# A change to a kernel

A Trainium2 kernel in raw Bass. Each change is traced through the code before it is run; then its result is given, and at the end why.

## The inputs

From the reference program:

~~~python
kernel_name = 'mk_macaron_d1_jaxref_r8_1c05da'
_drawn_inputs = setup_inputs
def setup_inputs(seed: int=0):
    np.random.seed(seed)
    _w = jnp.asarray
    def _L0_attn_setup():
        import jax, jax.numpy as jnp
        import numpy as np
        LR = 0.001
        def _mlp(params, h):
            W1, b1, W2, b2 = params
            return jax.nn.silu(h @ W1 + b1) @ W2 + b2
        key = jax.random.key(seed)
        ks = jax.random.split(key, 6)
        B, S, D = (8, 256, 128)
        sc = 1.0 / np.sqrt(D)
        x = jax.random.normal(ks[0], (B, S, D), dtype=jnp.float32)
        W_Q = jax.random.normal(ks[1], (D, D), dtype=jnp.float32) * sc
        W_KV = jax.random.normal(ks[2], (D, 2 * D), dtype=jnp.float32) * sc
        W1 = jax.random.normal(ks[3], (D, D), dtype=jnp.float32) * sc
        b1 = jnp.zeros((D,), dtype=jnp.float32)
        W2 = jax.random.normal(ks[4], (D, D), dtype=jnp.float32) * sc
        b2 = jnp.zeros((D,), dtype=jnp.float32)
        return {'x': x, 'W_Q': W_Q, 'W_KV': W_KV, 'W1': W1, 'b1': b1, 'W2': W2, 'b2': b2}
    _L0_attn_in = _L0_attn_setup()
    def _L0_ffn_setup():
        import jax, jax.numpy as jnp
        import numpy as np
        TOP_K = 2
        def _mlp(x, w_fc, w_proj):
            return jnp.square(jax.nn.relu(x @ w_fc.T)) @ w_proj.T
        key = jax.random.key(seed)
        ks = jax.random.split(key, 6)
        B, S, D, E = (4, 256, 128, 8)
        d_ff = 4 * D
        x = jax.random.normal(ks[0], (B, S, D), dtype=jnp.float32)
        router_w = jax.random.normal(ks[1], (E, D), dtype=jnp.float32) * 0.02
        w_fc = jax.random.normal(ks[2], (E, d_ff, D), dtype=jnp.float32) * 0.02
        w_proj = jax.random.normal(ks[3], (E, D, d_ff), dtype=jnp.float32) * 0.02
        shared_fc = jax.random.normal(ks[4], (d_ff, D), dtype=jnp.float32) * 0.02
        shared_proj = jax.random.normal(ks[5], (D, d_ff), dtype=jnp.float32) * 0.02
        return {'x': x, 'router_w': router_w, 'w_fc': w_fc, 'w_proj': w_proj, 'shared_fc': shared_fc, 'shared_proj': shared_proj}
    _L0_ffn_in = _L0_ffn_setup()
    _d = {'L0_attn_x': _L0_attn_in['x'], 'L0_attn_W_Q': _L0_attn_in['W_Q'], 'L0_attn_W_KV': _L0_attn_in['W_KV'], 'L0_attn_W1': _L0_attn_in['W1'], 'L0_attn_b1': _L0_attn_in['b1'], 'L0_attn_W2': _L0_attn_in['W2'], 'L0_attn_b2': _L0_attn_in['b2'], 'L0_ffn_router_w': _L0_ffn_in['router_w'], 'L0_ffn_w_fc': _L0_ffn_in['w_fc'], 'L0_ffn_w_proj': _L0_ffn_in['w_proj'], 'L0_ffn_shared_fc': _L0_ffn_in['shared_fc'], 'L0_ffn_shared_proj': _L0_ffn_in['shared_proj']}
    _x0 = _d['L0_attn_x']
    _d['L0_attn_x'] = jax.random.normal(jax.random.fold_in(jax.random.key(seed), 1), (2, 1024, 128), dtype=_x0.dtype)
    del _x0
    return _d
def setup_inputs(seed=0):
    import zlib
    import numpy as np
    out = dict(_drawn_inputs(seed))
    spreads = {'L0_attn_b1': (0.0, 0.1), 'L0_attn_b2': (0.0, 0.1)}
    factors = {'L0_attn_W_KV': 4.576,
     'L0_ffn_router_w': 3.979,
     'L0_ffn_w_fc': 3.785,
     'L0_ffn_w_proj': 3.454}
    for name, (base, spread) in spreads.items():
        noise = np.random.default_rng([zlib.crc32(name.encode()), seed]).standard_normal(out[name].shape)
        drawn = base * np.exp(spread * noise) if base else spread * noise
        out[name] = jnp.asarray(drawn.astype(out[name].dtype))
    for name, factor in factors.items():
        out[name] = (out[name] * factor).astype(out[name].dtype)
    return out
~~~

## The kernel

This version passes the check below. Parts that the changes do not touch are left out, as marked.

~~~python
from contextlib import ExitStack
from dataclasses import dataclass, field
from typing import Any
import concourse.bass as bass
from concourse import mybir
ALU = mybir.AluOpType
ACT = mybir.ActivationFunctionType
AX = mybir.AxisListType
F32 = mybir.dt.float32
F32R = mybir.dt.float32r
I32 = mybir.dt.int32
U32 = mybir.dt.uint32
P = 128
B = 2
S = 1024
T = B * S
STEPS = P // B
NBLK = T // P
GRP = 4
NG = NBLK // GRP
COLS = GRP * P
E = 8
TOPK = 2
FJ = 4
F = FJ * P
NS = NBLK
NT = T * TOPK // P + E - 1
NTILES = NS + NT
NQ = (NT + GRP - 1) // GRP
ROW = P + 2
PAD_ROW = 1 << 20
PER_WORD = 8
NWORDS = (NT + PER_WORD - 1) // PER_WORD
YBUFS = 4
NLOADS = 3
PER_LOAD = (E + 1) // NLOADS
AHEAD = 3
ROUNDS = 3
FIRST_AHEAD = 4
TOL = 3e-5
LR = 1e-3
GRAD = LR * 2.0 / (B * P)
EPS = 1e-5
# ... lines 44 to 93 left out
def mk_macaron(nc, x, wq, wkv, w1, b1, w2, w2t, b2, router, experts, out):
    with ExitStack() as ctx:
        def sb(name, shape, dt=F32):
            return ctx.enter_context(nc.sbuf_tensor(name, shape, dt))
        def psum(name):
            return ctx.enter_context(nc.psum_tensor(name, [P, 512], F32))
        def sem(name):
            return ctx.enter_context(nc.semaphore(name))
        bank = [psum(f"bank{i}") for i in range(8)]
# ... lines 103 to 105 left out
        ln_t = sb("ln_t", [P, T])
        fc_parts = sb("fc_parts", [P, 2, E + 1, F], F32R)
        proj_w = sb("proj_w", [P, E + 1, F])
        stage = sb("stage", [P, (E + 1) * 2 * FJ * P])
# ... lines 110 to 134 left out
        logits = sb("logits", [P, NBLK, E])
        probs = sb("probs", [P, NBLK, E])
# ... lines 137 to 155 left out
        lnT_hi, lnT_lo = rounded[:, 0, :], rounded[:, 1, :]
# ... lines 157 to 189 left out
        slots_dram = [nc.dram_tensor(f"slots_dram{f}", (NT * P, ROW), F32) for f in range(2)]
        y_dram = nc.dram_tensor("y_dram", (TOPK * T, P), F32)
# ... lines 192 to 204 left out
        shifted_done = sem("shifted_done")
        exp_done = sem("exp_done")
        ln_copied = sem("ln_copied")
        lnT_hi_done = sem("lnT_hi_done")
        lnT_lo_done = sem("lnT_lo_done")
# ... lines 210 to 230 left out
        proj_in = sem("proj_in")
        w_hi_done = sem("w_hi_done")
        w_lo_done = sem("w_lo_done")
        outT_copied = sem("outT_copied")
        out_rows_done = sem("out_rows_done")
# ... lines 236 to 280 left out
        def chain_sems(name):
            return {n: sem(f"{name}_{n}") for n in (
                "h_done", "a_done", "th_done", "y_done", "t_done", "aa_mm", "aa_done", "rows_done", "e_done",
                "u_done", "slope_done", "da_done", "ee_mm", "ee_done", "et_done", "erows_done", "d_done")}
# ... lines 285 to 294 left out
        def dve_link(dve, ins, at):
            at[0] += 1
            ins.then_inc(dve_step, 1)
            dve.wait_ge(dve_step, at[0])
        def silu_rest(dst, pre, bias, gate):
            return nc.vector.scalar_tensor_tensor(dst, pre, bias, gate, ALU.add, ALU.mult)
        def col(block):
            return bass.ds(block * P, P)
        def rsqrt(dve, at, n):
            X, Y, Z = rs_x[:, 0:n], rs_y[:, 0:n], rs_t[:, 0:n]
            dve_link(dve, nc.vector.tensor_scalar(Z.bitcast(I32), X.bitcast(I32), 1, None, ALU.logical_shift_right), at)
            dve_link(dve, nc.vector.tensor_scalar(Y.bitcast(I32), Z.bitcast(I32), -1.0, float(0x5F3759DF),
                                                  ALU.mult, ALU.add), at)
            for _ in range(3):
                dve_link(dve, nc.vector.tensor_tensor(Z, X, Y, ALU.mult), at)
                dve_link(dve, nc.vector.scalar_tensor_tensor(Z, Z, -0.5, Y, ALU.mult, ALU.mult), at)
                dve_link(dve, nc.vector.scalar_tensor_tensor(Y, Z, 1.5, Y, ALU.add, ALU.mult), at)
        def norm_stats(dve, at, g):
            for b in range(g * GRP, (g + 1) * GRP):
                last = nc.vector.bn_stats(stats[:, b, :], res[:, b, :])
            at[0] += 1
            last.then_inc(dve_step, 1)
            return at[0]
        def norm_moments(dve, at, g, stats_there):
            dve.wait_ge(dve_step, stats_there)
            for b in range(g * GRP, (g + 1) * GRP):
                last = nc.vector.bn_aggr(mv[:, b, :], stats[:, b, :])
            at[0] += 1
            last.then_inc(dve_step, 1)
        def normalise(dve, at):
            dve.wait_ge(dve_step, at[0])
            dve_link(dve, nc.vector.tensor_scalar(rs_x[:, 0:NBLK], mv[:, :, 1], EPS, None, ALU.add), at)
            rsqrt(dve, at, NBLK)
            for b in range(NBLK):
                nc.vector.tensor_scalar(ln[:, b, :], res[:, b, :], mv[:, b, 0:1], rs_y[:, b:b + 1],
                                        ALU.subtract, ALU.mult).then_inc(ln_done, 1)
        def route(dve, at, f):
            n3 = [P, NBLK, E]
            dve.wait_ge(logits_done, f + 1)
            dve_link(dve, nc.vector.tensor_copy(logits[:], bank[6][:, 0:NBLK * E]
                                                .rearrange("p (b e) -> p b e", e=E)), at)
            dve_link(dve, nc.vector.tensor_reduce(stat1[:], logits[:], AX.X, ALU.max), at)
            nc.vector.tensor_tensor(logits[:], logits[:], stat1[:].unsqueeze(2).to_broadcast(n3),
                                    ALU.subtract).then_inc(shifted_done, 1)
            dve.wait_ge(exp_done, f + 1)
            dve_link(dve, nc.vector.tensor_reduce(stat1[:], probs[:], AX.X, ALU.add), at)
            dve_link(dve, nc.vector.reciprocal(stat2[:], stat1[:]), at)
            dve_link(dve, nc.vector.tensor_tensor(probs[:], probs[:], stat2[:].unsqueeze(2).to_broadcast(n3),
                                                  ALU.mult), at)
            for b in range(NBLK):
                last = nc.vector.max(top[:, b, :], probs[:, b, :])
            dve_link(dve, last, at)
            for b in range(NBLK):
                last = nc.vector.max_index(topi[:, b, :], top[:, b, :], probs[:, b, :])
            dve_link(dve, last, at)
            dve_link(dve, nc.vector.tensor_copy(topif[:], topi[:, :, 0:TOPK]), at)
# ... lines 351 to 371 left out
            flat = upto[:].rearrange("p e b -> p (e b)")
            dve_link(dve, nc.vector.tensor_tensor(flat, flat, in_block, ALU.subtract), at)
            dve_link(dve, nc.vector.tensor_tensor(flat, flat, before, ALU.add), at)
            dve_link(dve, nc.vector.tensor_tensor(n_tiles[:], end_tile[:], n_tiles[:], ALU.subtract), at)
            dve_link(dve, nc.vector.scalar_tensor_tensor(place[:], n_tiles[:].unsqueeze(2).to_broadcast(eb), float(P),
                                                         upto[:], ALU.mult, ALU.add), at)
# ... lines 378 to 393 left out
        def add_out_rows(dve, g):
            dve.wait_ge(out_rows_done, g + 1)
            r = res[:].rearrange("p b d -> p (b d)")[:, g * COLS:(g + 1) * COLS]
            return nc.vector.tensor_tensor(r, r, bank[5][:], ALU.add).then_inc(res_done, 1)
        def tiles_of_buf(n):
            return (NT - n + YBUFS - 1) // YBUFS
        def load_params(eng, done):
            for dst, src in ((w1_sb, w1), (w2_sb, w2), (w2t_sb, w2t), (b1_sb, b1.rearrange("(p a) -> p a", a=1)),
                             (b2_sb, b2.rearrange("(p a) -> p a", a=1))):
                eng.dma_start(dst[:], src).then_inc(done, 16)
        def pe_ln_columns(pe, r, g):
            if g >= 2:
                if r == 1:
                    pe.wait_ge(lnT_copied, NG + g - 1)
                else:
                    pe.wait_ge(lnT_hi_done, r // 2 * NG + g - 1)
            pe.wait_ge(ln_done, r * NBLK + (g + 1) * GRP)
            for b in range(GRP):
                last = nc.tensor.transpose(bank[g % 2][:, b * P:(b + 1) * P], ln[:, g * GRP + b, :], ident[:])
            last.then_inc(lnT_done, 1)
        def pe_route(pe, f):
            for g in range(NG + 1):
                if g < NG:
                    pe_ln_columns(pe, 2 * f, g)
                if g:
                    pe.wait_ge(lnT_copied, 2 * f * NG + g)
                    for b in range((g - 1) * GRP, g * GRP):
                        last = nc.tensor.matmul(bank[6][:, b * E:(b + 1) * E], ln_t[:, b * P:(b + 1) * P],
                                                router_sb[:], start=True, stop=True)
            last.then_inc(logits_done, 1)
# ... lines 424 to 428 left out
        def tile_q(i):
            return (i - NS) // GRP
        def tile_cols(i):
            return slice((i - NS) % GRP * P, ((i - NS) % GRP + 1) * P)
        def pe_tiles(pe, f):
            n0 = f * NTILES
            def transposed(q):
                pe.wait_ge(tiles_in[q], 16 * (f + 1))
                n = f * NQ + q
                if n >= 2:
                    pe.wait_ge(tileT_lo_done, n - 1)
                for t in range(q * GRP, min((q + 1) * GRP, NT)):
                    last = nc.tensor.transpose(bank[6 + q % 2][:, t % GRP * P:(t % GRP + 1) * P], tiles[:, t, 0:P],
                                               ident[:])
                last.then_inc(tileT_done, 1)
            def fc(i, k):
                if i < NS:
                    pe.wait_ge(lnT_lo_done, f * NG + i // GRP + 1)
                    x_hi, x_lo = (x[:, i * P:(i + 1) * P] for x in (lnT_hi, lnT_lo))
                else:
                    pe.wait_ge(tileT_lo_done, f * NQ + tile_q(i) + 1)
                    x_hi, x_lo = (x[:, tile_q(i) % 2, tile_cols(i)] for x in (tileT_hi, tileT_lo))
                if f == 0 and i in (0, NS):
                    pe.wait_ge(w_lo_done, E + 1 if i else 1)
                    pe.wait_ge(proj_in, 16)
                if n0 + i >= 2:
                    pe.wait_ge(sq_done, n0 + i - 1)
                wide = bank[i % 2][:]
                nc.tensor.matmul(wide, x_hi, fc_parts[:, 0, k, :], start=True, stop=False)
                nc.tensor.matmul(wide, x_hi, fc_parts[:, 1, k, :], start=False, stop=False)
                nc.tensor.matmul(wide, x_lo, fc_parts[:, 0, k, :], start=False, stop=True).then_inc(fc_done, 1)
            def squares_transposed(i):
                pe.wait_ge(sq_done, n0 + i + 1)
                if n0 + i >= 2:
                    pe.wait_ge(hidT_done, n0 + i - 1)
                for j in range(FJ):
                    last = nc.tensor.transpose(bank[2 + i % 2][:, j * P:(j + 1) * P],
                                               sq[:, i % 2, j * P:(j + 1) * P], ident[:])
                last.then_inc(sqT_done, 1)
            def project(i, k):
                pe.wait_ge(hidT_done, n0 + i + 1)
                if n0 + i >= 2:
                    pe.wait_ge(y_made, n0 + i - 1)
                for j in range(FJ):
                    f_cols = slice(j * P, (j + 1) * P)
                    last = nc.tensor.matmul(bank[4 + i % 2][:, 0:P], hid_t[:, i % 2, f_cols], proj_w[:, k, f_cols],
                                            start=j == 0, stop=j == FJ - 1)
                last.then_inc(proj_done, 1)
            experts = {i: 0 for i in range(NS)}
            for i in range(NTILES + 2):
                if i == NS // 2:
                    pe.wait_ge(words_done, f + 1)
                    packed = [pe.value_load(words[0:1, n:n + 1], min_val=0, max_val=(1 << 24) - 1)
                              for n in range(NWORDS)]
                    for t in range(NT):
                        experts[NS + t] = bass.ds(((packed[t // PER_WORD] >> (3 * (t % PER_WORD))) & 7) + 1, 1)
                if i < NTILES:
                    fc(i, experts[i])
                if 1 <= i <= NTILES:
                    squares_transposed(i - 1)
                if i >= 2:
                    project(i - 2, experts[i - 2])
                if (i + 3 - NS) % GRP == 0 and 0 <= tile_q(i + 3) < NQ:
                    transposed(tile_q(i + 3))
        def pe_out_rows(pe, g):
            pe.wait_ge(outT_copied, g + 1)
            if g:
                pe.wait_ge(res_done, NG + g)
            for b in range(GRP):
                last = nc.tensor.transpose(bank[5][:, b * P:(b + 1) * P], q_out[:, g % 2, b * P:(b + 1) * P], ident[:])
            last.then_inc(out_rows_done, 1)
        def act_ffn(act, f):
            for g in range(NG):
                act_ln_columns(act, 2 * f, g)
                nc.scalar.copy(lnT_hi[:, g * COLS:(g + 1) * COLS], bank[g % 2][:]).then_inc(lnT_hi_done, 1)
            if f == 0:
                for k in range(E + 1):
                    if k % PER_LOAD == 0:
                        act.wait_ge(w_in[k // PER_LOAD], 16)
                    nc.scalar.copy(fc_parts[:, 0, k, :], stage[:, k * F:(k + 1) * F]).then_inc(w_hi_done, 1)
            for g in range(NG):
                nc.scalar.copy(rows[:, 1, g * GRP:(g + 1) * GRP, 0:P], ln[:, g * GRP:(g + 1) * GRP, :])\
                  .then_inc(ln_copied, 1)
            act.wait_ge(shifted_done, f + 1)
            nc.scalar.activation(probs[:], logits[:], ACT.Exp).then_inc(exp_done, 1)
            act_tiles(act, f)
        def act_ln_columns(act, r, g):
            act.wait_ge(lnT_done, r * NG + g + 1)
            nc.scalar.copy(ln_t[:, g * COLS:(g + 1) * COLS], bank[g % 2][:]).then_inc(lnT_copied, 1)
        def act_tiles(act, f):
            n0 = f * NTILES
            def transposed(q):
                act.wait_ge(tileT_done, f * NQ + q + 1)
                if q >= 2:
                    act.wait_ge(fc_done, n0 + NS + (q - 1) * GRP)
                n = min(GRP, NT - q * GRP) * P
                nc.scalar.copy(tileT_hi[:, q % 2, 0:n], bank[6 + q % 2][:, 0:n]).then_inc(tileT_hi_done, 1)
            def rectified(i):
                act.wait_ge(fc_done, n0 + i + 1)
                if n0 + i >= 2:
                    act.wait_ge(sq_done, n0 + i - 1)
                nc.scalar.activation(relu[:, i % 2, :], bank[i % 2][:], ACT.Relu).then_inc(relu_done, 1)
            def hidden(i):
                act.wait_ge(sqT_done, n0 + i + 1)
                if n0 + i >= 2:
                    act.wait_ge(proj_done, n0 + i - 1)
                nc.scalar.copy(hid_t[:, i % 2, :], bank[2 + i % 2][:]).then_inc(hidT_done, 1)
            def weighted(i):
                t = i - NS
                act.wait_ge(proj_done, n0 + i + 1)
                n = f * tiles_of_buf(t % YBUFS) + t // YBUFS
                if n:
                    act.wait_ge(y_stored[t % YBUFS], 16 * n)
                nc.scalar.mul(y_out[:, t % YBUFS, :], bank[4 + i % 2][:, 0:P], tiles[:, t, P + 1:P + 2])\
                  .then_inc(y_made, 1)
            for i in range(NTILES + 2):
                if i < NTILES:
                    rectified(i)
                if 1 <= i <= NTILES:
                    hidden(i - 1)
                if i - 2 >= NS:
                    weighted(i - 2)
                if (i + 3 - NS) % GRP == 0 and 0 <= tile_q(i + 3) < NQ:
                    transposed(tile_q(i + 3))
        def pe_keys(pe):
            for g in range(NG + 2):
                if g < NG:
                    pe_ln_columns(pe, 1, g)
                if 1 <= g <= NG:
                    u = g - 1
                    cols = slice(u * COLS, (u + 1) * COLS)
                    pe.wait_ge(lnT_copied, NG + u + 1)
                    for done, w, out_bank in ((kcol_done, wkv_sb[:, 0:P], 2), (vcol_done, wkv_sb[:, P:2 * P], 3),
                                              (qcol_done, wq_sb[:], 4)):
                        if u:
                            pe.wait_ge(done, u)
                        nc.tensor.matmul(bank[out_bank][:], w, ln_t[:, cols], start=True,
                                         stop=True).then_inc(kv_mm_done, 1)
                if g >= 2:
# ... lines 568 to 580 left out
        def act_keys(act):
            for g in range(NG + 2):
                if g < NG:
                    act_ln_columns(act, 1, g)
                if 1 <= g <= NG:
                    u = g - 1
                    act.wait_ge(kv_mm_done, 3 * u + 1)
                    nc.scalar.copy(k_t[:, u * COLS:(u + 1) * COLS], bank[2][:]).then_inc(kcol_done, 1)
                if g >= 2:
                    u = g - 2
                    act.wait_ge(kT_done, u + 1)
                    nc.scalar.copy(k_rows[:, u * GRP:(u + 1) * GRP, :].rearrange("p b d -> p (b d)"),
                                   bank[5][:]).then_inc(krows_copied, 1)
        def dve_keys(dve):
            for u in range(NG + 1):
                if u < NG:
                    cols = slice(u * COLS, (u + 1) * COLS)
                    dve.wait_ge(kv_mm_done, 3 * u + 2)
                    nc.vector.tensor_copy(v_t[:, cols], bank[3][:]).then_inc(vcol_done, 1)
                    dve.wait_ge(kv_mm_done, 3 * u + 3)
                    nc.vector.tensor_copy(q_t[:, cols], bank[4][:]).then_inc(qcol_done, 1)
                if u:
                    dve.wait_ge(kk_mm_done, u)
# ... lines 604 to 606 left out
        START_PARAMS = ("b1_half", "ahead_w1", "ahead_b1_half", "ahead_b1", "ahead_w2", "ahead_b2", "ahead_w2t")
        PARAMS = ("w1", "b1_half", "b1", "ahead_w1", "ahead_b1_half", "ahead_b1", "w2", "b2", "ahead_w2", "ahead_b2",
                  "w2t", "ahead_w2t")
        AHEAD_PARAMS = tuple(name for name in PARAMS if name.startswith("ahead"))
        def params_at(turn, name):
            if turn < 0:
                return START_PARAMS.index(name) + 1
            if turn == 0:
                return len(START_PARAMS) + AHEAD_PARAMS.index(name) + 1
            return len(START_PARAMS) + len(AHEAD_PARAMS) + (turn - 1) * len(PARAMS) + PARAMS.index(name) + 1
        def first_steps():
            steps = []
            for i in range(FIRST_AHEAD):
                to = 2 if i == FIRST_AHEAD - 1 else i % 2
                steps.append(Step(ahead, i, i, 0, to, steps[-1] if steps else None))
            return steps
        def turn_steps(turn):
            n = FIRST_AHEAD + AHEAD * turn
            earlier = Step(ahead, n - 1, n - 1, turn, 2)
            late, early = [], []
            for r in range(ROUNDS):
                late.append(Step(final, ROUNDS * turn + r, (ROUNDS - 1) * turn + r, turn, r,
                                 late[-1] if r else earlier, r < ROUNDS - 1))
                early.append(Step(ahead, n + r, n + r, turn + 1, r, early[-1] if r else None))
            return late, early if turn < NBLK - 1 else []
        def as_kind(step, ap):
            return ap.bitcast(F32) if step.chain is final and step.old.chain is ahead else ap
        def pe_h(pe, step, turn):
            x, old = step.chain, step.old
# ... lines 636 to 649 left out
        def pe_y(pe, step, turn):
# ... lines 651 to 660 left out
            pe.wait_ge(x.a_done, step.n + 1)
            if fresh and (x is ahead or turn):
                pe.wait_ge(params_done, params_at(turn, "ahead_w2" if x is ahead else "w2"))
            mm(x.y_bank, x.w2, x.a, start=old is None).then_inc(x.y_done, 1)
            if fresh and (x is ahead or turn):
                pe.wait_ge(params_done, params_at(turn, "ahead_w2t" if x is ahead else "w2t"))
            if step.n:
# ... lines 668 to 673 left out
        def pe_da(pe, step):
            x, old = step.chain, step.old
            if old is not None:
                pe.wait_ge(x.rows_done, step.n + 1)
                pe.wait_ge(old.chain.ee_done, old.m + 1)
                mm(x.d_bank, as_kind(step, old.chain.ee[:, old.to, :]), x.rows[:, 0:P], stop=False)
            pe.wait_ge(x.e_done, step.n + 1)
            mm(x.d_bank, x.e, x.w2t, start=old is None).then_inc(x.da_done, 1)
        def pe_products(pe, step):
            x = step.chain
            if step.products:
                mm(x.y_bank, x.e, x.e).then_inc(x.ee_mm, 1)
            pe.wait_ge(x.rows_done, step.n + 1)
            pe.wait_ge(x.u_done, step.n + 1)
            nc.tensor.transpose(x.t_bank[:, 2 * P:3 * P], x.e.bitcast(F32), ident[:]).then_inc(x.et_done, 1)
        def pe_update1(pe, step, done):
            x = step.chain
            d_now = x.ed[:, step.to, 1, :]
            pe.wait_ge(x.d_done, step.n + 1)
            mm(x.d_bank, k_rows[:, step.block, :], d_now.bitcast(F32))
            nc.tensor.matmul(x.d_bank[:, P:P + 2], d_now, x.rows[:, P:P + 2], start=True, stop=True).then_inc(done, 1)
        def pe_update2(pe, step, done):
            x = step.chain
            e_now = x.ed[:, step.to, 0, :]
            pe.wait_ge(x.erows_done, step.n + 1)
            mm(x.t_bank, x.rows[:, 0:P], e_now)
            nc.tensor.matmul(x.t_bank[:, P:2 * P + 2], e_now, x.rows[:], start=True, stop=True).then_inc(done, 1)
        def act_silu(act, step, turn):
            x = step.chain
            act.wait_ge(x.h_done, step.n + 1)
            if step.old is None or step.old.chain is not x:
                if x is final and turn == 0:
                    act.wait_ge(params_done, params_at(-1, "b1_half"))
                else:
                    act.wait_ge(params_done, params_at(turn, "ahead_b1" if x is ahead else "b1"))
            nc.scalar.activation(x.a, x.h_bank[:, 0:P], ACT.Silu, bias=x.b1).then_inc(x.a_done, 1)
            nc.scalar.activation(x.th, x.h_bank[:, 0:P], ACT.Tanh, bias=x.b1_half, scale=0.5).then_inc(x.th_done, 1)
        def act_rows(act, step):
            x = step.chain
            act.wait_ge(x.t_done, step.n + 1)
            nc.scalar.copy(x.rows[:, 0:P], x.t_bank[:, 0:P]).then_inc(x.rows_done, 1)
        def act_erows(act, step, turn):
            x = step.chain
            act.wait_ge(x.et_done, step.n + 1)
            if x is final and turn:
                if step.to == ROUNDS - 2:
                    act.wait_ge(gap_made, turn)
                elif step.to == ROUNDS - 1:
                    act.wait_ge(new_squared, turn + 1)
            nc.scalar.copy(x.ed[:, step.to, 0, :], x.t_bank[:, 2 * P:3 * P]).then_inc(x.erows_done, 1)
        def dve_e(dve, step, turn):
            x = step.chain
# ... lines 726 to 729 left out
            nc.vector.scalar_tensor_tensor(x.e, x.y_bank[:, 0:P], x.b2, v_t[:, col(step.block)], ALU.add,
                                           ALU.subtract).then_inc(x.e_done, 1)
            if step.products:
                dve.wait_ge(x.aa_mm, step.m + 1)
                nc.vector.scalar_tensor_tensor(x.aa[:, step.to, :], x.h_bank[:, 0:P], 1.0, mask, ALU.add,
                                               ALU.mult).then_inc(x.aa_done, 1)
            dve.wait_ge(x.rows_done, step.n + 1)
            nc.vector.scalar_tensor_tensor(x.u, x.rows[:, 0:P].bitcast(F32), 1.0, x.t_bank[:, P:2 * P], ALU.subtract,
                                           ALU.mult).then_inc(x.u_done, 1)
        def dve_d(dve, step):
            x = step.chain
            dve.wait_ge(x.da_done, step.n + 1)
            dve.wait_ge(x.slope_done, step.n + 1)
            nc.vector.scalar_tensor_tensor(x.ed[:, step.to, 1, :], x.slope, 1.0, x.d_bank[:, 0:P], ALU.subtract,
                                           ALU.mult).then_inc(x.d_done, 1)
        def dve_ee(dve, step):
            x = step.chain
            if step.products:
                dve.wait_ge(x.ee_mm, step.m + 1)
                nc.vector.tensor_tensor(x.ee[:, step.to, :], x.y_bank[:, 0:P], mask, ALU.mult).then_inc(x.ee_done, 1)
        def pool_slope(pool, step):
            x = step.chain
            pool.wait_ge(x.u_done, step.n + 1)
            nc.gpsimd.tensor_tensor(x.slope, x.u, x.rows[:, 0:P].bitcast(F32), ALU.subtract).then_inc(x.slope_done, 1)
        QY_BANK = (4, 6, 7, 0)
        def mm(out_bank, lhs_t, rhs, start=True, stop=True):
            return nc.tensor.matmul(out_bank[:, 0:P], lhs_t, rhs, start=start, stop=stop)
# ... lines 757 to 759 left out
        def _(sp):
# ... lines 761 to 764 left out
            for n in range(NLOADS):
                k = slice(n * PER_LOAD, (n + 1) * PER_LOAD)
                sp.dma_start(stage[:, n * PER_LOAD * F:(n + 1) * PER_LOAD * F].rearrange("p (k c) -> p k c", c=F),
                             experts[:, k, 0, :]).then_inc(w_in[n], 16)
            sp.dma_start(proj_w[:], experts[:, :, 1, :]).then_inc(proj_in, 16)
# ... lines 770 to 772 left out
            def fill(f):
                sp.dma_start(slots_dram[f].ap().rearrange("(t p) c -> p t c", p=P),
                             pad[:].unsqueeze(1).to_broadcast([P, NT, ROW])).then_inc(filled, 16)
            def sp_tiles(f):
                if f == 0:
                    sp.wait_ge(w_lo_done, E + 1)
                sp.wait_ge(scattered, 16 * TOPK * NBLK * (f + 1))
                by_slot = slots_dram[f].ap().rearrange("(t p) c -> p t c", p=P)
                for q in range(NQ):
                    t = slice(q * GRP, min((q + 1) * GRP, NT))
                    sp.dma_start(tiles[:, t, :], by_slot[:, t, :]).then_inc(tiles_in[q], 16)
                for n in range(YBUFS):
                    sp.wait_ge(y_stored[n], 16 * tiles_of_buf(n) * (f + 1))
                for g in range(NG):
                    for k in range(TOPK):
                        sp.dma_start(y_rows[:, k, g * COLS:(g + 1) * COLS].rearrange("p (b d) -> p b d", d=P),
                                     y_dram.ap()[k * T + g * COLS:k * T + (g + 1) * COLS, :]
                                     .rearrange("(b p) d -> p b d", p=P)).then_inc(y_in[g], 16)
            sp.wait_ge(consts_made, 2)
# ... lines 792 to 806 left out
        def _(pool):
# ... lines 808 to 818 left out
            nc.gpsimd.memset(ones[:], 1.0).then_inc(consts_made, 1)
            pool.wait_ge(consts_made, 1)
            nc.gpsimd.iota(iota_e[:], pattern=[[0, NBLK], [1, E]], base=0, channel_multiplier=0,
                           allow_small_or_imprecise_dtypes=True)
            nc.gpsimd.iota(fill_steps[:], pattern=[[0, E], [P, NBLK]], base=0, channel_multiplier=0,
                           allow_small_or_imprecise_dtypes=True)
            nc.gpsimd.iota(tile_no[:], pattern=[[1, NWORDS * PER_WORD]], base=0, channel_multiplier=0,
                           allow_small_or_imprecise_dtypes=True)
            for k in range(TOPK):
                nc.gpsimd.iota(rows[:, k, :, P].bitcast(I32), pattern=[[P, NBLK]], base=k * T, channel_multiplier=1)
            nc.gpsimd.memset(pad[:, P:P + 1].bitcast(I32), PAD_ROW)
            nc.gpsimd.memset(restart[:, :, 0], 0.0)
            nc.gpsimd.affine_select(out=earlier[:], in_=earlier[:], compare_op=ALU.is_gt, fill=0.0, base=0,
                                    pattern=[[1, P]], channel_multiplier=-1)
            nc.gpsimd.affine_select(out=ident[:], in_=ident[:], compare_op=ALU.not_equal, fill=1.0, base=0,
                                    pattern=[[-1, P]], channel_multiplier=1).then_inc(consts_made, 1)
            for b in range(B):
                h = slice(b * STEPS, (b + 1) * STEPS)
                pool.wait_ge(consts_made, 2 + b)
                nc.gpsimd.affine_select(out=nmask[h], in_=nmask[h], compare_op=ALU.is_gt, fill=0.0, base=0,
                                        pattern=[[0, B], [1, STEPS]], channel_multiplier=-1)
                nc.gpsimd.affine_select(out=kmask[h], in_=kmask[h], compare_op=ALU.is_gt, fill=0.0, base=0,
                                        pattern=[[0, B], [1, STEPS]], channel_multiplier=-1)
                nc.gpsimd.affine_select(out=rowmask[h], in_=rowmask[h], compare_op=ALU.not_equal, fill=1.0,
                                        base=0, pattern=[[-1, STEPS]], channel_multiplier=1)\
                  .then_inc(consts_made, 1)
            pool.wait_ge(consts_made, 2 + B)
            def pool_tiles(f):
                for g in range(NG):
                    cols = slice(g * COLS, (g + 1) * COLS)
                    pool.wait_ge(lnT_hi_done, f * NG + g + 1)
                    nc.gpsimd.tensor_tensor(lnT_lo[:, cols], ln_t[:, cols], lnT_hi[:, cols].bitcast(F32),
                                            ALU.subtract).then_inc(lnT_lo_done, 1)
                if f == 0:
                    for k in range(E + 1):
                        pool.wait_ge(w_hi_done, k + 1)
                        nc.gpsimd.tensor_tensor(fc_parts[:, 1, k, :], stage[:, k * F:(k + 1) * F],
                                                fc_parts[:, 0, k, :].bitcast(F32), ALU.subtract).then_inc(w_lo_done, 1)
                pool.wait_ge(filled, 16 * (f + 1))
                pool.wait_ge(slots_done, f + 1)
                pool.wait_ge(ln_copied, NG * (f + 1))
                for b in range(NBLK):
                    for k in range(TOPK):
                        n = k * NBLK + b
                        nc.gpsimd.indirect_dma_start(slots_dram[f].ap(),
                                                     bass.IndirectOffsetOnAxis(slots[:, n:n + 1], 0),
                                                     rows[:, k, b, :], None, bounds_check=NT * P - 1,
                                                     oob_is_err=False).then_inc(scattered, 16)
                for t in range(NT):
                    pool.wait_ge(y_made, f * NTILES + NS + t + 1)
                    nc.gpsimd.indirect_dma_start(y_dram.ap(),
                                                 bass.IndirectOffsetOnAxis(tiles[:, t, P:P + 1].bitcast(U32), 0),
                                                 y_out[:, t % YBUFS, :], None, bounds_check=TOPK * T - 1,
                                                 oob_is_err=False).then_inc(y_stored[t % YBUFS], 16)
            pool_tiles(0)
            pool.wait_ge(kcol_done, 1)
            nc.gpsimd.memset(squares[:], 0.0).then_inc(new_squared, 1)
            for g in range(NG):
                pool.wait_ge(kcol_done, g + 1)
                nc.gpsimd.tensor_copy(k_r[:, g * COLS:(g + 1) * COLS], k_t[:, g * COLS:(g + 1) * COLS])\
                  .then_inc(kr_done, 1)
                pool.wait_ge(kk_done, g + 1)
                nc.gpsimd.tensor_copy(kk_r[:, g * GRP:(g + 1) * GRP, :], kk[:, g * GRP:(g + 1) * GRP, :])\
                  .then_inc(kkr_done, 1)
            new = last_ed[:, ROUNDS - 1]
            def square_gap(turn):
                pool.wait_ge(gap_made, turn)
                nc.gpsimd.tensor_tensor(gap_sq, gap, gap, ALU.mult).then_inc(gap_squared, 1)
            def add_gap(turn):
                pool.wait_ge(gap_squared, turn)
                pool.wait_ge(new_squared, 1)
                nc.gpsimd.tensor_tensor(squares[:, 2:4, :], squares[:, 2:4, :], gap_sq, ALU.add)\
                  .then_inc(gap_done, 1)
            def square_new(turn):
                nc.gpsimd.tensor_tensor(new_sq, new, new, ALU.mult).then_inc(new_squared, 1)
            def add_new(turn):
                pool.wait_ge(new_squared, turn + 1)
                nc.gpsimd.tensor_tensor(squares[:, 0:2, :], squares[:, 0:2, :], new_sq, ALU.add)\
                  .then_inc(gap_done, 1)
            for step in first_steps():
                pool_slope(pool, step)
            for turn in range(NBLK):
                late, early = turn_steps(turn)
                between = [square_gap, add_gap, square_new, add_new] if turn else []
                for r in range(ROUNDS):
                    for step in late[r:r + 1] + early[r:r + 1]:
                        pool_slope(pool, step)
                    for part in between[:2]:
                        part(turn)
                    between = between[2:]
                pool.wait_ge(final.erows_done, ROUNDS * (turn + 1))
                pool.wait_ge(final.d_done, ROUNDS * (turn + 1))
                nc.gpsimd.tensor_tensor(gap, new, last_ed[:, ROUNDS - 2], ALU.subtract).then_inc(gap_made, 1)
            for part in (square_gap, add_gap, square_new, add_new):
                part(NBLK)
            pool_tiles(1)
        @block.scalar
        def _(act):
# ... lines 917 to 941 left out
            with act.If(ok == 0):
                act.wait_ge(params_in, 16 * 12)
                with act.Fori(0, NBLK) as c:
                    act.wait_ge(s_upd, c * STEPS + 1)
                    nc.scalar.copy(krow_now[:], k_rows[:, bass.ds(c, 1), :].rearrange("p a d -> p (a d)"))\
                      .then_inc(s_know, 1)
                    with act.Fori(0, STEPS) as t:
# ... lines 949 to 951 left out
                        act.wait_ge(s_aT, n1)
                        nc.scalar.copy(a_rows[:], bank[5][:, 0:P]).then_inc(s_arows, 1)
                        act.wait_ge(s_slopeT, n1)
                        nc.scalar.copy(slope_rows[:], bank[7][:, 0:P]).then_inc(s_sloperows, 1)
                act.wait_ge(s_params, 5 * S + 1)
            for g in range(NG):
# ... lines 958 to 967 left out
        def _(dve):
            at = [0]
            dve.sem_inc(s_params, 1)
            def update(params, signal):
                for w, sums, count in params:
                    dve.wait_ge(s_upd, count)
                    nc.vector.tensor_tensor(w, w, sums, ALU.subtract).then_inc(signal, 1)
            def start_params():
                nc.vector.tensor_scalar(b1_half[:], b1_sb[:], 0.5, None, ALU.mult).then_inc(params_done, 1)
                nc.vector.tensor_copy(ahead_w1[:], w1_sb[:]).then_inc(params_done, 1)
                nc.vector.tensor_scalar(ahead_b1_half[:], b1_sb[:], 0.5, None, ALU.mult).then_inc(params_done, 1)
                nc.vector.tensor_copy(ahead_b1[:], b1_sb[:]).then_inc(params_done, 1)
                nc.vector.tensor_copy(ahead_w2[:], w2_sb[:]).then_inc(params_done, 1)
                nc.vector.tensor_copy(ahead_b2[:], b2_sb[:]).then_inc(params_done, 1)
                nc.vector.tensor_copy(ahead_w2t[:], w2t_sb[:]).then_inc(params_done, 1)
            def moved_by(dst, sums, rate, src):
                nc.vector.scalar_tensor_tensor(dst, sums, rate, src, ALU.mult, ALU.add).then_inc(params_done, 1)
# ... lines 985 to 993 left out
                    if turn >= 0:
                        dve.wait_ge(params_done, params_at(turn + 1, "b1"))
                    moved_by(a.w1, a.d_bank[:, 0:P], 0.5 * GRAD, f.w1)
                    moved_by(a.b1_half, a.d_bank[:, P:P + 1], 0.25 * GRAD, f.b1_half)
                    moved_by(a.b1, a.d_bank[:, P:P + 1], 0.5 * GRAD, f.b1)
                if turn >= 0:
                    dve.wait_ge(upd2_done, turn + 1)
                    moved_by(f.w2, f.t_bank[:, 0:P], -GRAD, f.w2)
                    moved_by(f.b2, f.t_bank[:, 2 * P:2 * P + 1], -GRAD, f.b2)
                if more:
                    dve.wait_ge(ahead_upd2, turn + 2)
                    if turn >= 0:
                        dve.wait_ge(params_done, params_at(turn + 1, "b2"))
                    moved_by(a.w2, a.t_bank[:, 0:P], -GRAD, f.w2)
                    moved_by(a.b2, a.t_bank[:, 2 * P:2 * P + 1], -GRAD, f.b2)
                if turn >= 0:
                    moved_by(f.w2t, f.t_bank[:, P:2 * P], -GRAD, f.w2t)
                if more:
                    if turn >= 0:
                        dve.wait_ge(params_done, params_at(turn + 1, "w2t"))
                    moved_by(a.w2t, a.t_bank[:, P:2 * P], -GRAD, f.w2t)
            def layer_norm():
                for g in range(NG):
                    stats_there = norm_stats(dve, at, g)
                for g in range(NG):
                    norm_moments(dve, at, g, stats_there)
                normalise(dve, at)
            def tiles_of(f):
                n0 = f * NTILES
                def transposed(q):
                    dve.wait_ge(tileT_hi_done, f * NQ + q + 1)
                    n = min(GRP, NT - q * GRP) * P
                    nc.vector.tensor_tensor(tileT_lo[:, q % 2, 0:n], bank[6 + q % 2][:, 0:n],
                                            tileT_hi[:, q % 2, 0:n].bitcast(F32), ALU.subtract)\
                      .then_inc(tileT_lo_done, 1)
                def squared(i):
                    dve.wait_ge(relu_done, n0 + i + 1)
                    if n0 + i >= 2:
                        dve.wait_ge(sqT_done, n0 + i - 1)
                    nc.vector.tensor_tensor(sq[:, i % 2, :], bank[i % 2][:], relu[:, i % 2, :], ALU.mult)\
                      .then_inc(sq_done, 1)
                def add_shared(i):
                    dve.wait_ge(proj_done, n0 + i + 1)
                    nc.vector.scalar_tensor_tensor(res[:, i, :], bank[4 + i % 2][:, 0:P], 0.5, res[:, i, :],
                                                   ALU.mult, ALU.add).then_inc(y_made, 1)
                for i in range(NTILES + 2):
                    if i < NTILES:
                        squared(i)
                    if 2 <= i < NS + 2:
                        add_shared(i - 2)
                    if (i + 3 - NS) % GRP == 0 and 0 <= tile_q(i + 3) < NQ:
                        transposed(tile_q(i + 3))
            def add_routed(f):
                r = res[:].rearrange("p b d -> p (b d)")
                dve.wait_ge(y_made, f * NTILES + NS)
                for n in range(NG + 1):
                    if n < NG:
                        g = slice(n * COLS, (n + 1) * COLS)
                        dve.wait_ge(y_in[n], 32 * (f + 1))
                        nc.vector.tensor_tensor(r[:, g], r[:, g], y_rows[:, 0, g], ALU.add).then_inc(y_added, 1)
                    if n:
                        g = slice((n - 1) * COLS, n * COLS)
                        dve.wait_ge(y_added, f * NG + n)
                        nc.vector.tensor_tensor(r[:, g], r[:, g], y_rows[:, 1, g], ALU.add).then_inc(res_done, 1)
            dve.wait_ge(x_in, 16 * B)
            dve.wait_ge(consts_made, 2 + B)
            layer_norm()
            route(dve, at, 0)
            tiles_of(0)
            add_routed(0)
            dve.wait_ge(res_done, NG)
            layer_norm()
            dve_keys(dve)
            dve.wait_ge(vcol_done, NG)
            dve.wait_ge(params_in, 16 * 7)
            start_params()
            for step in first_steps():
                dve_e(dve, step, -1)
                dve_d(dve, step)
                dve_ee(dve, step)
            update_params(-1, True)
            for turn in range(NBLK):
                late, early = turn_steps(turn)
                for r in range(ROUNDS):
                    dve_e(dve, late[r], turn)
                    if early:
                        dve_e(dve, early[r], turn)
                    dve_d(dve, late[r])
                    dve_ee(dve, late[r])
                    if early:
                        dve_d(dve, early[r])
                        dve_ee(dve, early[r])
                update_params(turn, bool(early))
            dve.wait_ge(gap_done, 2 * NBLK)
            nc.vector.tensor_reduce(norms[:], squares[:], AX.X, ALU.add).then_inc(norms_done, 1)
# ... lines 1089 to 1097 left out
            with dve.If(ok == 0):
                dve.wait_ge(params_in, 16 * 12)
                with dve.Fori(0, NBLK) as c:
                    with dve.Fori(0, STEPS) as t:
                        n = c * STEPS + t
                        own = rowmask[:, bass.ds(t, 1)]
                        dve.wait_ge(s_params, 5 * n + 1)
                        nc.vector.tensor_scalar(v_now[:], v_t[:, col(c)], b2_sb[:], GRAD, ALU.subtract,
                                                ALU.mult).then_inc(s_step, 1)
                        dve.wait_ge(s_step, 3 * n + 1)
# ... lines 1108 to 1110 left out
                        nc.vector.scalar_tensor_tensor(e_t[:], bank[1][:, 0:P], GRAD, v_now[:], ALU.mult,
                                                       ALU.subtract).then_inc(s_e, 1)
                        dve.wait_ge(s_a, n + 1)
                        nc.vector.scalar_tensor_tensor(slope_u[:], sg[:], 1.0, a_t[:], ALU.subtract,
                                                       ALU.mult).then_inc(s_step, 1)
                        dve.wait_ge(s_step, 3 * n + 2)
                        nc.vector.tensor_tensor(slope[:], sg[:], slope_u[:], ALU.subtract).then_inc(s_slope, 1)
                        dve.wait_ge(s_eT, n + 1)
                        nc.vector.tensor_scalar(ed_rows[:, 0, 0, :], bank[6][:, 0:P], own, None,
                                                ALU.mult).then_inc(s_ed, 1)
                        dve.wait_ge(s_da, n + 1)
                        dve.wait_ge(s_sloperows, n + 1)
                        nc.vector.tensor_tensor(ed_rows[:, 1, 1, :], bank[2][:, 0:P], slope_rows[:],
                                                ALU.mult).then_inc(s_step, 1)
                        dve.wait_ge(s_step, 3 * n + 3)
                        nc.vector.tensor_scalar(ed_rows[:, 0, 1, :], ed_rows[:, 1, 1, :], own, None,
                                                ALU.mult).then_inc(s_ed, 1)
                        update(((w2_sb[:], bank[3][:, 0:P], n + 2), (w2t_sb[:], bank[4][:, 0:P], n + 2),
                                (b2_sb[:], bank[6][:, 0:1], n + 2), (w1_sb[:], bank[0][:, 0:P], n + 2),
                                (b1_sb[:], bank[5][:, 0:1], n + 2)), s_params)
                dve.wait_ge(s_params, 5 * S + 1)
            for g in range(NG):
                add_out_rows(dve, g)
                dve.wait_ge(res_done, NG + g + 1)
                if g:
                    norm_moments(dve, at, g - 1, stats_there)
                stats_there = norm_stats(dve, at, g)
            norm_moments(dve, at, NG - 1, stats_there)
            normalise(dve, at)
            route(dve, at, 1)
            tiles_of(1)
            add_routed(1)
        @block.tensor
        def _(pe):
            pe.sem_inc(s_upd, 1)
            pe.wait_ge(consts_made, 2 + B)
            pe.wait_ge(weights_in, 16)
            pe_route(pe, 0)
            pe_tiles(pe, 0)
            pe.wait_ge(params_in, 16 * 7)
            pe_keys(pe)
            pe.wait_ge(kk_done, NG)
            for step in first_steps():
                if step.n == 0:
                    pe.wait_ge(kr_done, 1)
                elif step.n == 1:
                    pe.wait_ge(kkr_done, 1)
                pe_h(pe, step, -1)
                pe_y(pe, step, -1)
                pe_da(pe, step)
                pe_products(pe, step)
            pe_update1(pe, step, ahead_upd1)
            pe_update2(pe, step, ahead_upd2)
            for turn in range(NBLK):
                late, early = turn_steps(turn)
                for r in range(ROUNDS):
                    pe_h(pe, late[r], turn)
# ... lines 1168 to 1219 left out
            for g in range(NG):
                nc.tensor.matmul(bank[g][:], w1_sb[:], q_t[:, g * COLS:(g + 1) * COLS],
                                 start=True, stop=True).then_inc(qh_done, 1)
            for g in range(NG):
# ... lines 1224 to 1230 left out
def kernel(**inputs):
# ... lines 1232 to 1252 left out
    args = {n: nc.dram_tensor(n, v.shape, mybir.dt.from_np(v.dtype), kind="ExternalInput").ap()
            for n, v in arrays.items()}
    out = nc.dram_tensor("out", (B, S, P), F32, kind="ExternalOutput").ap()
# ... lines 1256 to 1259 left out
~~~

## The check

Each version is built for the chip and then run in the instruction-level simulator with its race detector on. The run must end, and the outputs must be finite and agree with the reference within bounds. A version can fail by a data race, a semaphore race, a deadlock, NaN or inf, wrong values, a read of memory that it has not written, or a refusal by the build. The simulator fills memory that was never written with NaN and refuses most reads of bytes that still belong to an earlier tile.

## Change 1, to the kernel above

~~~diff
--- before.py
+++ after.py
@@ -498,19 +498,19 @@
                 last = nc.tensor.transpose(bank[5][:, b * P:(b + 1) * P], q_out[:, g % 2, b * P:(b + 1) * P], ident[:])
             last.then_inc(out_rows_done, 1)
         def act_ffn(act, f):
-            for g in range(NG):
-                act_ln_columns(act, 2 * f, g)
-                nc.scalar.copy(lnT_hi[:, g * COLS:(g + 1) * COLS], bank[g % 2][:]).then_inc(lnT_hi_done, 1)
             if f == 0:
                 for k in range(E + 1):
                     if k % PER_LOAD == 0:
                         act.wait_ge(w_in[k // PER_LOAD], 16)
                     nc.scalar.copy(fc_parts[:, 0, k, :], stage[:, k * F:(k + 1) * F]).then_inc(w_hi_done, 1)
             for g in range(NG):
+                act_ln_columns(act, 2 * f, g)
+                nc.scalar.copy(lnT_hi[:, g * COLS:(g + 1) * COLS], bank[g % 2][:]).then_inc(lnT_hi_done, 1)
+            act.wait_ge(shifted_done, f + 1)
+            nc.scalar.activation(probs[:], logits[:], ACT.Exp).then_inc(exp_done, 1)
+            for g in range(NG):
                 nc.scalar.copy(rows[:, 1, g * GRP:(g + 1) * GRP, 0:P], ln[:, g * GRP:(g + 1) * GRP, :])\
                   .then_inc(ln_copied, 1)
-            act.wait_ge(shifted_done, f + 1)
-            nc.scalar.activation(probs[:], logits[:], ACT.Exp).then_inc(exp_done, 1)
             act_tiles(act, f)
         def act_ln_columns(act, r, g):
             act.wait_ge(lnT_done, r * NG + g + 1)
@@ -844,16 +844,6 @@
                   .then_inc(consts_made, 1)
             pool.wait_ge(consts_made, 2 + B)
             def pool_tiles(f):
-                for g in range(NG):
-                    cols = slice(g * COLS, (g + 1) * COLS)
-                    pool.wait_ge(lnT_hi_done, f * NG + g + 1)
-                    nc.gpsimd.tensor_tensor(lnT_lo[:, cols], ln_t[:, cols], lnT_hi[:, cols].bitcast(F32),
-                                            ALU.subtract).then_inc(lnT_lo_done, 1)
-                if f == 0:
-                    for k in range(E + 1):
-                        pool.wait_ge(w_hi_done, k + 1)
-                        nc.gpsimd.tensor_tensor(fc_parts[:, 1, k, :], stage[:, k * F:(k + 1) * F],
-                                                fc_parts[:, 0, k, :].bitcast(F32), ALU.subtract).then_inc(w_lo_done, 1)
                 pool.wait_ge(filled, 16 * (f + 1))
                 pool.wait_ge(slots_done, f + 1)
                 pool.wait_ge(ln_copied, NG * (f + 1))
@@ -1018,6 +1008,16 @@
                 for g in range(NG):
                     norm_moments(dve, at, g, stats_there)
                 normalise(dve, at)
+            def weights_low(k):
+                dve.wait_ge(w_hi_done, k + 1)
+                nc.vector.tensor_tensor(fc_parts[:, 1, k, :], stage[:, k * F:(k + 1) * F],
+                                        fc_parts[:, 0, k, :].bitcast(F32), ALU.subtract).then_inc(w_lo_done, 1)
+            def columns_low(f):
+                for g in range(NG):
+                    cols = slice(g * COLS, (g + 1) * COLS)
+                    dve.wait_ge(lnT_hi_done, f * NG + g + 1)
+                    nc.vector.tensor_tensor(lnT_lo[:, cols], ln_t[:, cols], lnT_hi[:, cols].bitcast(F32),
+                                            ALU.subtract).then_inc(lnT_lo_done, 1)
             def tiles_of(f):
                 n0 = f * NTILES
                 def transposed(q):
@@ -1041,6 +1041,8 @@
                         squared(i)
                     if 2 <= i < NS + 2:
                         add_shared(i - 2)
+                    if f == 0 and 2 <= i < E + 2:
+                        weights_low(i - 1)
                     if (i + 3 - NS) % GRP == 0 and 0 <= tile_q(i + 3) < NQ:
                         transposed(tile_q(i + 3))
             def add_routed(f):
@@ -1058,6 +1060,8 @@
             dve.wait_ge(x_in, 16 * B)
             dve.wait_ge(consts_made, 2 + B)
             layer_norm()
+            columns_low(0)
+            weights_low(0)
             route(dve, at, 0)
             tiles_of(0)
             add_routed(0)
@@ -1137,6 +1141,7 @@
                 stats_there = norm_stats(dve, at, g)
             norm_moments(dve, at, NG - 1, stats_there)
             normalise(dve, at)
+            columns_low(1)
             route(dve, at, 1)
             tiles_of(1)
             add_routed(1)
~~~

### Trace

1. The hunks in order:
 - `act_ffn`: the `fc_parts[:, 0, k, :]` copies (`w_in`, `w_hi_done`) move ahead of the `ln_t`/`lnT_hi` copies out of banks 0/1. The `Exp` (`shifted_done`, `exp_done`) moves ahead of the `rows[:, 1, ...]` copies (`ln_copied`).
 - `pool_tiles`: loses the `lnT_lo` subtractions (`lnT_lo_done`) and the `fc_parts[:, 1, k, :]` subtractions (`w_lo_done`).
 - New DVE helpers `weights_low(k)` and `columns_low(f)` hold those subtractions.
 - `tiles_of`: calls `weights_low(i - 1)` for 2 <= i < E + 2 when f is 0.
 - DVE main line, first FFN: `columns_low(0)`, `weights_low(0)` between `layer_norm()` and `route`.
 - DVE main line, second FFN: `columns_low(1)` between `normalise` and `route`.

2. ACT, weights first. Can ACT block on `act.wait_ge(w_in[k // PER_LOAD], 16)`? With E = 8, PER_LOAD = 3, the waits fall at k = 0, 3, 6 on `w_in[0..2]`. SP issues those three loads with no printed wait on FFN work; lines 761 to 764 are left out. No printed consumer that they need sits behind ACT's `ln` copies. ACT only starts its column copies later.

3. Route cycle, f = 0. DVE after `normalise` waits `lnT_hi_done` 1, 2, 3, 4. ACT needs `lnT_done` 1..4 from `pe_ln_columns`, which needs `ln_done` 4, 8, 12, 16 (all from `normalise`) and, at g = 2 and 3, `lnT_hi_done` 1 and 2. PE's router matmuls need only `lnT_copied` 1..4. Thus nothing on PE up to the fourth transposed group waits for a DVE instruction behind `columns_low`. Then `weights_low(0)` waits `w_hi_done` 1, already behind ACT. `route` waits `logits_done` 1; ACT reaches `Exp` after its fourth column copy with no wait on `ln_copied`. The chain advances.

4. PE start of tiles. `fc(0)` waits `lnT_lo_done` 1, `w_lo_done` 1, `proj_in` 16. `lnT_lo_done` is 4 and `w_lo_done` 1 before DVE enters `route`. `squared(0)` needs `relu_done` 1, from ACT, which arrives in `act_tiles` after the `rows` copies. Those copies wait for nothing. No cycle here.

5. Count of `w_lo_done`. `weights_low(0)` gives 1; i = 2 gives k = 1, total 2; i = 5 gives k = 4, total 5; i = 9 gives k = 8, total 9. At f = 1 there are none, and no wait asks above E + 1 = 9. `fc(16)` waits 9. Does DVE reach i = 9 without `fc(16)`? `squared(9)` needs `relu_done` 10, thus `fc(9)`; PE does that at trip 9. `add_shared(7)` needs `proj_done` 8, which PE issues at trip 9 as `project(7)`. Before that PE waits `words_done` at trip 8, which `route` is to supply before `tiles_of`; the increment is in the left-out part. NS = 16, NTILES = 55.

6. The earlier PE stop is `transposed(0)`, at i with i + 3 = 16, so i = 13. It waits `tiles_in[0]`, which SP issues after `w_lo_done` 9 and all `scattered`. `w_lo_done` 9 needs DVE only through trip 9, and the scatter needs `slots_done`, `ln_copied` 4 and `filled` 16. PE trip 13 is past the trips that DVE needs. This closes the deadlock question at f = 0.

7. Does DVE's write of `fc_parts[:, 1, k, :]` collide with PE reads? Tiles 0..15 read index 0 only (`experts = {i: 0 for i in range(NS)}`); DVE writes indices 1..8 in that period. Indexed reads, `& 7) + 1`, start at `fc(16)`, after 9. The hi halves follow too: each `weights_low(k)` waited `w_hi_done` k + 1, so 9 implies all hi copies.

8. Is `stage` still valid when DVE reads it late? `sp_tiles` has `sp.wait_ge(w_lo_done, E + 1)` before loading `tiles`, which suggests shared bytes; the declarations are left out. The wait still counts the last subtraction, wherever it runs, and it covers ACT's reads through `w_hi_done`. `y_rows` loads follow on the same SP stream after `y_stored`.

9. `lnT_lo` and `ln_t` lifetimes. `columns_low(g)` waits `lnT_hi_done` g + 1, which ACT raises after both its `ln_t` and `lnT_hi` copies of that group; the Trainium skill calls ScalarE's queue strict FIFO. The next `ln_t` writer is `act_ln_columns(act, 1, g)`, after `act_tiles`, whose `fc_done` waits follow `lnT_lo_done`. At f = 1, DVE overwrites `lnT_lo` after waiting every `proj_done` of f = 0, so the old PE reads are over.

10. Bank 1: `fc(1)` overwrites what the fourth `lnT_hi` copy reads. At f = 0 the chain is firm: `w_lo_done` 1 follows `columns_low(0)` on DVE, hence `lnT_hi_done` 4. At f = 1 `fc(1)` waits only `lnT_lo_done` 5 in the printed lines. Does the change weaken anything there? The tail of `pe_route` is left out. `Exp` still stands after all column copies on ACT, so whatever PE waits for from the far side of `exp_done` still implies them; and DVE now finishes all `lnT_lo` before `route`. The ordering into `route` is stronger than before.

11. f = 1 progress. DVE waits `lnT_hi_done` 5..8; ACT in `act_ffn(act, 1)` skips weights, PE transposes on `ln_done` 36, 40, 44, 48, which `normalise` has issued. `lnT_lo_done` becomes 5..8, matching `f * NG + i // GRP + 1`.

12. Removed Pool waits: `lnT_hi_done` and `w_hi_done`. The scatter reads `rows`, `slots`; the waits on `filled`, `slots_done`, `ln_copied` remain. `ln_copied` comes after ACT's `lnT_done` waits, hence after all 16 `ln_done`, so direct reads of normalised rows stay ordered. Later Pool writes such as `k_r` follow `y_made` of all tiles. At f = 1 DVE has waited `gap_done` 2 * NBLK, which orders it after Pool's attention work.

13. `Exp` before the `rows` copies: `Exp` touches `probs` and `logits` only and keeps `shifted_done`. Pool alone waits `ln_copied`, and the value 4(f + 1) is unchanged.

14. `y_made` has two incrementers, DVE's `add_shared` and ACT's `weighted`. The crossover is at `add_shared(15)`, DVE trip 17. `project(17)` comes after `squares_transposed(18)`, which waits `sq_done` 19, and `squared(18)` stands behind `add_shared(15)` on DVE. The inserted work ends at trip 9, so that order is untouched.

15. Operand legality. The new DVE inputs are two SBUF tensors. The tensors start at partition 0, so the two inputs share a quadrant, the case that the Trainium skill asks for on VectorE. `ln_t` slices are 512 fp32, `fc_parts` slices 512 fp32r; `tileT_lo` is already a DVE subtraction with the same bitcast. Values: each is the same fp32 subtraction. Same-engine hazards: neither input is written by DVE nearby, and `route` opens with `logits_done`; `dve_step` is not touched, so `at` counts hold.

16. Weighing: no fault was found. The riskiest new access is the late DVE read of `stage` and write of `fc_parts` during the shared tiles; `pe.wait_ge(w_lo_done, E + 1 if i else 1)` and SP's `w_lo_done` wait close it. The forecast is a pass, with residual doubt from left-out lines of `route` and `pe_route`.

Verdict before the run: it passes the check (chance of passing: 91 in 100).

### Result

The version passed the check. It also gave the right result on a Trainium2 chip.

## Why change 1 passed

A near version deadlocked:

~~~text
DeadlockException: Deadlock detected!
simulate(): machine quiescent with 15 timeline(s) still parked — deadlock:
  Core 0: ACT waits for PE, PE waits for SP, SP waits for DVE, DVE waits for ACT.
  The program has branches, so an instruction said to be still to come may never run.
  Core 0: ACT is stuck at I-1201 (TensorCopy, kernel.py:525): tileT_done (Sem129) is 0 and must be >= 1. PE I-5643 (Matmult, kernel.py:441) would add 1, but comes 3 instructions after I-5640, where PE is stuck; 19 more instructions would add to it.
[cut]
~~~

From that version to this one:

~~~diff
--- before.py
+++ after.py
@@ -1042,6 +1042,6 @@
                     if 2 <= i < NS + 2:
                         add_shared(i - 2)
-                    if f == 0 and i % 2 and i // 2 < E:
-                        weights_low(i // 2 + 1)
+                    if f == 0 and 2 <= i < E + 2:
+                        weights_low(i - 1)
                     if (i + 3 - NS) % GRP == 0 and 0 <= tile_q(i + 3) < NQ:
                         transposed(tile_q(i + 3))
~~~

The place most likely to break was a four-way wait at trip 13, where `(i + 3 - NS) % GRP == 0 and 0 <= tile_q(i + 3) < NQ` first holds (13 + 3 - 16 = 0; at trips 1, 5 and 9 the remainder is also 0, but `tile_q` is negative).

There PE runs `pe.wait_ge(tiles_in[q], 16 * (f + 1))` for q = 0. SP issues that load only after `sp.wait_ge(w_lo_done, E + 1)`, that is 9. ACT then needs `tileT_done` 1 from PE, and DVE's `transposed(0)` needs `tileT_hi_done` 1 from ACT. So all nine DVE subtractions must stand before DVE's trip-13 `transposed`.

`if f == 0 and 2 <= i < E + 2:` ends with `weights_low(8)` at trip 9. To get through it DVE needs `relu_done` 10, `sqT_done` 8, `proj_done` 8 and `w_hi_done` 9. ACT raises `w_hi_done` before `act_tiles` and `relu_done` 10 after PE's `fc(9)`; all that PE owes to these stands in its trips up to 9.

The near version's `i % 2 and i // 2 < E` called `weights_low(7)` at trip 13 and `weights_low(8)` at trip 15, so `w_lo_done` stood at 8. Its message fits: ACT stuck on `tileT_done` 0, PE stuck three instructions before the increment (the first of four transposes), and the loop ACT, PE, SP, DVE. The message printed names DVE without its instruction; `tileT_hi_done` is likely its wait.

The rule comes from the code: each engine's stream is blocked by its own wait, so a producer placed behind that wait cannot run until the wait is met, and never runs if the wait depends on it.

The trace in hindsight. Steps 5 and 6 decided it: they set the ninth subtraction at trip 9 against the PE stop at trip 13. Step 6 did not mention that DVE and ACT also stop in trip 13.

Step 9's "after waiting every `proj_done` of f = 0" holds only indirectly: DVE's `add_shared` itself waits up to 16 of 55, and the rest reach DVE through ACT's `weighted`, Pool's `y_stored` and SP's `y_in`, which `add_routed(0)` waits for. The first 16 already suffice, since only tiles 0 to 15 read `lnT_lo`.

Step 10 is false in "`fc(1)` waits only `lnT_lo_done` 5 in the printed lines": at f = 1 it also waits `sq_done` 55 (`n0 + i - 1`). That is the last square of f = 0, so it does not order the fourth `lnT_hi` copy, and the step's question stands as it was put.

Steps 5, 8 and 10 leaned on left-out lines of `route`, the declarations and `pe_route`. The run passing, and the chip's right result, settle those doubts for this version.

To carry over. When work that feeds a semaphore moves into another engine's unrolled loop, compare the trip of its last increment with the trip at which that engine first blocks on a chain needing the full count.
